# A change to a kernel

A Trainium2 kernel in raw Bass. Each change is traced through the code before it is run; then its result is given, and at the end why.

## The inputs

From the reference program:

~~~python
kernel_name = 'mk_xattn_ffn_d2_seqx_r8_b82d88'
~~~

The reference program's inputs, by name, type and shape:

~~~text
x: float32 [1, 1024, 128]
ctx_1024: float32 [1, 6404, 128]
L0_xattn_ln_m_g: float32 [128]
L0_xattn_ln_m_b: float32 [128]
L0_xattn_ln_l_g: float32 [128]
L0_xattn_ln_l_b: float32 [128]
L0_xattn_Wq: float32 [128, 1024]
L0_xattn_Wkv: float32 [128, 2048]
L0_xattn_Wout: float32 [1024, 128]
L0_ffn_controller: float32 [128, 32, 4]
L0_ffn_f1: float32 [128, 32, 4, 32]
L0_ffn_bias: float32 [32, 4, 32]
L0_ffn_f2: float32 [32, 4, 32, 128]
L1_xattn_w_cq: float32 [128]
L1_xattn_b_cq: float32 []
L1_xattn_w_c: float32 [128]
L1_xattn_b_c: float32 []
L1_xattn_w_q: float32 [128]
L1_xattn_b_q: float32 []
L1_xattn_W_l: float32 [128, 512]
L1_xattn_b_l: float32 [128]
L1_ffn_Wc: float32 [128, 32, 4]
L1_ffn_bc: float32 [32, 4]
L1_ffn_W1: float32 [32, 4, 128, 32]
L1_ffn_b1: float32 [32, 4, 32]
L1_ffn_W2: float32 [32, 4, 128, 32]
L1_ffn_b2: float32 [32, 4, 128]
~~~

## The kernel

This version passes the check below. Parts that the changes do not touch are left out, as marked.

~~~python
# ... lines 1 to 3 stand in the diff
F32 = mybir.dt.float32
F16 = mybir.dt.float16
BF16 = mybir.dt.bfloat16
ALU = mybir.AluOpType
ACT = mybir.ActivationFunctionType
AX = mybir.AxisListType
P = 128
TOKENS, CONTEXT, D = 1024, 6404, 128
TOKEN_TILES = TOKENS // P
CTX_TILES = CONTEXT // P
CTX_ROWS = CTX_TILES * P
TAIL = CONTEXT - CTX_ROWS
EPS = 1e-5
HEADS, DH = 16, 64
INNER = HEADS * DH
KEYS = CONTEXT + TOKENS
FULL_TILES = CTX_TILES + TOKEN_TILES
KEY_TILES = FULL_TILES + 1
LATENT_COL = CTX_TILES * P
BANK = 512
K_CHUNKS = -(-KEYS // BANK)
VCOLS = 2 * DH + 1
HALF = TOKENS // 2
PAIRS = FULL_TILES // 2
UNITS = 2 * (PAIRS + 1)
# ... lines 29 to 35 left out
class Steps:
    def __init__(self, engine, sem):
        self.engine, self.sem, self.count = engine, sem, 0
    def done(self, instruction):
        instruction.then_inc(self.sem, 1)
        self.count += 1
    def link(self, instruction):
        self.done(instruction)
        self.engine.wait_ge(self.sem, self.count)
class Scope(ExitStack):
# ... lines 46 to 49 left out
    def sb(self, name, shape, dtype=F32):
        return self.enter_context(self.nc.sbuf_tensor(f"{self.name}_{name}", shape, dtype))
    def ps(self, name, shape, dtype=F32):
        return self.enter_context(self.nc.psum_tensor(f"{self.name}_{name}", shape, dtype))
    def sem(self, name):
        sem = self.nc.alloc_semaphore(name=f"{self.name}_{name}")
# ... lines 56 to 73 left out
def norm_moments(dve, steps, ns, lo, hi, n=P):
    st = ns.stats
    a, b, var, mean = (t[0:n, lo:hi] for t in (ns.a, ns.b, ns.var, ns.mean))
    steps.done(dve.tensor_tensor(a, st[0:n, lo:hi, 1], st[0:n, lo:hi, 4], op=ALU.add))
    steps.done(dve.tensor_tensor(b, st[0:n, lo:hi, 1], st[0:n, lo:hi, 4], op=ALU.subtract))
    steps.link(dve.tensor_tensor(var, st[0:n, lo:hi, 2], st[0:n, lo:hi, 5], op=ALU.add))
    steps.done(dve.tensor_scalar(mean, a, 0.5, None, ALU.mult))
    steps.done(dve.tensor_scalar(var, var, 1.0 / D, EPS, ALU.mult, ALU.add))
# ... lines 82 to 94 left out
def normalize(dve, out, in_, ns, t, n=P):
    return dve.tensor_scalar(out, in_, ns.mean[0:n, t:t + 1], ns.rstd[0:n, t:t + 1], ALU.subtract, ALU.mult)
def column(vector):
    return vector.rearrange("(p one) -> p one", one=1)
def spread_columns(a, n):
    return a.rearrange("p (k one) -> p k one", one=1).to_broadcast([a.shape[0], a.shape[1], n])
def stage_prepare(nc, pers, A):
    sc = Scope(nc, "prep", pers.whole)
    with sc:
        ctx = sc.sb("ctx", [P, CTX_TILES, D])
        tail = sc.sb("tail", [TAIL, D])
# ... lines 106 to 109 left out
        NF = 4
        full = sc.sb("full", [P, NF, BANK])
        T = [pers.banks[:, n, :] for n in range(NF)]
# ... lines 113 to 119 left out
        zeroed, ident_ready = sc.sem("zeroed"), sc.sem("ident_ready")
# ... lines 121 to 124 left out
        X, kvh, kvl, ident = pers.X, pers.kvh, pers.kvl, pers.ident
        def tiles_of(c):
            return [t for t in range(4 * c, min(4 * c + 4, KEY_TILES))]
        def width(c):
            return min(BANK, KEYS - c * BANK)
# ... lines 130 to 139 left out
        def _(act):
# ... lines 141 to 146 left out
            for n in range(CL):
                norm_sqrt(act, nk, n * PER, (n + 1) * PER, n + 1)
                if n == CL // 2:
                    act.wait_ge(w_in, 32)
                    act.activation(pers.wk_h[:, :], wkv[:, 0:INNER], ACT.Copy).then_inc(w_high, 1)
                    act.activation(pers.wq_h[:, :], wq[:, :], ACT.Copy).then_inc(w_high, 1)
                    act.activation(pers.wv_h[:, :], wkv[:, INNER:2 * INNER], ACT.Copy).then_inc(w_high, 1)
            norm_sqrt(act, nk, CTX_TILES, CTX_TILES + 1, CL + 1, TAIL)
            act.wait_ge(g_in, 64)
            for c in range(K_CHUNKS):
                act.wait_ge(transposed, c + 1)
                if c >= NF:
                    act.wait_ge(low_ready, c - NF + 1)
                w = width(c)
                parts = []
                for t in tiles_of(c):
                    n = TAIL if t == FULL_TILES else P
                    kind = 2 if CTX_TILES <= t < FULL_TILES else 0
# ... lines 165 to 169 left out
                for o0, o1, kind in parts:
                    g, b = gains[:, kind:kind + 1], gains[:, kind + 1:kind + 2]
                    last = act.activation(full[:, c % NF, o0:o1], T[c % NF][:, o0:o1], ACT.Identity, bias=b, scale=g)
                    if o1 == w:
                        last.then_inc(full_ready, 1)
                    last = act.activation(kvh[:, c * BANK + o0:c * BANK + o1], T[c % NF][:, o0:o1], ACT.Identity,
# ... lines 176 to 179 left out
        def _(pool):
            pool.memset(ident[:, :], 0.0).then_inc(zeroed, 1)
            pool.wait_ge(zeroed, 1)
            pool.affine_select(out=ident[:, :], in_=ident[:, :], compare_op=ALU.not_equal, fill=1.0, base=0,
                               pattern=[[-1, P]], channel_multiplier=1).then_inc(ident_ready, 1)
            pool.wait_ge(w_high, 3)
            pool.tensor_tensor(pers.wk_l[:, :], wkv[:, 0:INNER], pers.wk_h[:, :], op=ALU.subtract).then_inc(w_done, 1)
            pool.tensor_tensor(pers.wq_l[:, :], wq[:, :], pers.wq_h[:, :], op=ALU.subtract).then_inc(w_done, 1)
            pool.tensor_tensor(pers.wv_l[:, :], wkv[:, INNER:2 * INNER], pers.wv_h[:, :], op=ALU.subtract)\
                .then_inc(w_done, 1)
        @block.vector
        def _(dve):
# ... lines 192 to 213 left out
            steps.link(dve.bn_stats(nk.stats[0:TAIL, CTX_TILES, :], tail[:, :]))
            norm_moments(dve, steps, nk, CTX_TILES, CTX_TILES + 1, TAIL)
            norm_rstd(dve, steps, nk, 0, CTX_TILES, CL)
            norm_rstd(dve, steps, nk, CTX_TILES, CTX_TILES + 1, CL + 1, TAIL)
            def low_parts(c):
                dve.wait_ge(full_ready, c + 1)
                dve.wait_ge(high_ready, c + 1)
                k = slice(c * BANK, c * BANK + width(c))
                dve.tensor_tensor(kvl[:, k], full[:, c % NF, 0:width(c)], kvh[:, k], op=ALU.subtract)\
                   .then_inc(low_ready, 1)
            for c in range(K_CHUNKS):
                for t in tiles_of(c):
                    if t < CTX_TILES:
                        i = normalize(dve, ctx[:, t, :], ctx[:, t, :], nk, t)
                    elif t < FULL_TILES:
                        i = normalize(dve, lat[:, t - CTX_TILES, :], lat[:, t - CTX_TILES, :], nl, t - CTX_TILES)
                    else:
                        i = normalize(dve, tail[:, :], tail[:, :], nk, CTX_TILES, TAIL)
# ... lines 232 to 234 left out
            low_parts(K_CHUNKS - 2)
            low_parts(K_CHUNKS - 1)
        @block.tensor
        def _(pe):
            pe.wait_ge(ident_ready, 1)
            for c in range(K_CHUNKS):
                if c >= NF:
                    pe.wait_ge(high_ready, c - NF + 1)
                for t in tiles_of(c):
                    pe.wait_ge(tile_ready, t + 1)
                    n = TAIL if t == FULL_TILES else P
                    src = ctx[:, t, :] if t < CTX_TILES else lat[:, t - CTX_TILES, :] if t < FULL_TILES else tail[:, :]
                    last = pe.transpose(T[c % NF][:, (t % 4) * P:(t % 4) * P + n], src, ident[0:n, 0:n])
                last.then_inc(transposed, 1)
# ... lines 249 to 256 stand in the diff
        NP, NL = 3, 3
        prob = [sc.sb(f"prob{n}", [P, 2 * BANK]) for n in range(NP)]
        prob_low = [sc.sb(f"prob_low{n}", [P, 2 * BANK], F16) for n in range(NL)]
        NR = 2
        stage_h = [sc.sb(f"stage_h{n}", [P, BANK], F16) for n in range(NR)]
# ... lines 262 to 268 stand in the diff
        spare = sc.sb("spare", [P, 10])
        k_high = nc.dram_tensor("k_high", (INNER, KEYS), F16, kind="Internal").ap()
        k_low = nc.dram_tensor("k_low", (INNER, KEYS), F16, kind="Internal").ap()
        q_high = nc.dram_tensor("q_high", (INNER, TOKENS), F16, kind="Internal").ap()
        q_low = nc.dram_tensor("q_low", (INNER, TOKENS), F16, kind="Internal").ap()
        v_all = nc.dram_tensor("v_all", (HEADS * P, KEY_TILES * VCOLS), F16, kind="Internal").ap()
        S = [pers.banks[:, 2 * n:2 * n + 2, :].rearrange("p b q -> p (b q)") for n in range(2)]
        X = [pers.banks[:, 4 + n, :] for n in range(2)]
# ... lines 277 to 286 stand in the diff
        first_out = [sc.sem(f"first_out{n}") for n in range(NF)]
        first_copied, first_high = sc.sem("first_copied"), sc.sem("first_high")
        k_in, q_in, v_in = ([sc.sem(f"{n}_in{e}") for e in range(2)] for n in "kqv")
        kvh, kvl, ident, att = pers.kvh, pers.kvl, pers.ident, pers.att
# ... lines 291 to 296 stand in the diff
        OFFSET = 24
        Q_TASKS, KQ_TASKS = 2, 2 + K_CHUNKS
        V_TASKS = -(-KEY_TILES // 4)
        TASKS = KQ_TASKS + V_TASKS
        TASK_STEP = 3
        BACK_AT, FRONT_AT = 26, 56
        EARLY = 2 * (UNITS - OFFSET)
        FIRST_ORDER = [(j, c) for c in range(K_CHUNKS) for j in range(4)]
        FIRST_ORDER += [(4, c) for c in range(EARLY - len(FIRST_ORDER))]
        def dyn(i, size=1):
            return slice(i, i + size)
        def kwidth(c):
            return min(BANK, KEYS - c * BANK)
        def task_at(e, g):
            n = g // TASK_STEP
            if g % TASK_STEP or n >= (V_TASKS if e else KQ_TASKS):
                return None
            return KQ_TASKS + n if e else n
        def twidth(n):
            return BANK if n < Q_TASKS else kwidth(n - Q_TASKS)
        def vtiles(n):
            g = n - KQ_TASKS
            return list(range(4 * g, min(4 * g + 4, KEY_TILES)))
        def full_tiles(n):
            return sum(t < FULL_TILES for t in vtiles(n))
        def slots_at(b, e, g):
            n = 2 * ((g - OFFSET) % UNITS)
            return (b, e, n) if g < OFFSET else (b + 1, 1 - e, n)
        def first_place(n):
            if n < Q_TASKS:
                return qc[:, 0, n * BANK:(n + 1) * BANK]
            return kc[:, 0, (n - Q_TASKS) * BANK:(n - Q_TASKS) * BANK + twidth(n)]
        block = sc.enter_context(nc.Block())
        @block.sync
        def _(sp):
            def rows(b):
                return slice(b * DH, (b + 1) * DH)
            def write_kq(i, n, high, low, high_out, low_out):
                sp.wait_ge(y_split, i * TASKS + n + 1)
                r, w = slice(i * P, (i + 1) * P), twidth(n)
                if n < Q_TASKS:
                    oh, ol = (d[r, n * BANK:n * BANK + w] for d in (q_high, q_low))
                else:
                    c = (n - Q_TASKS) * BANK
                    oh, ol = (d[r, c:c + w] for d in (k_high, k_low))
                sp.dma_start(oh, high[:, 0:w]).then_inc(high_out, 16)
                sp.dma_start(ol, low[:, 0:w]).then_inc(low_out, 16)
            def write_v(i, n):
                sp.wait_ge(y_split, i * TASKS + n + 1)
                r, tt = (n - KQ_TASKS) % NR, vtiles(n)
                w = full_tiles(n)
                c = slice(tt[0] * VCOLS, (tt[0] + w) * VCOLS)
                o = v_all[2 * i * P:(2 * i + 2) * P, c].rearrange("(a p) c -> p a c", p=P)
                sp.dma_start(o, stage_v[r][:, :, 0:w, :].rearrange("p a t c -> p a (t c)")).then_inc(v_out[r], 16)
                if w < len(tt):
                    c = slice(FULL_TILES * VCOLS, KEY_TILES * VCOLS)
                    for a in range(2):
                        o = v_all[(2 * i + a) * P:(2 * i + a) * P + TAIL, c]
# ... lines 355 to 371 stand in the diff
                             v_all[m * P:(m + 1) * P, 0:whole]).then_inc(v_in[e], 16)
                sp.dma_start(v[0:TAIL, e, FULL_TILES, :], v_all[m * P:m * P + TAIL, whole:KEY_TILES * VCOLS])\
                  .then_inc(v_in[e], 16)
            for n in range(KQ_TASKS):
                write_kq(0, n, first_place(n), FIRST_LOW[n % NF], first_high, first_out[n % NF])
            sp.wait_ge(first_high, 16 * KQ_TASKS)
            for r in range(NF):
                sp.wait_ge(first_out[r], 16 * len(range(r, KQ_TASKS, NF)))
            half = KEYS // 2
            sp.dma_start(qc[DH:P, 0, :], q_low[rows(0), :]).then_inc(q_in[0], 16)
            sp.dma_start(qd[0:DH, 0, 0:HALF], q_high[rows(0), 0:HALF]).then_inc(q_in[0], 16)
# ... lines 383 to 395 stand in the diff
                for g in range(UNITS):
                    if g == 0 and b + 1 < HEADS:
                        if b:
                            sp.wait_ge(scored, b * UNITS)
                        if b and e:
# ... lines 401 to 409 stand in the diff
                        if n is not None and n < KQ_TASKS:
                            r = n % NR
                            write_kq(i + 1, n, stage_h[r], stage_l[r], kq_out[r], kq_out[r])
                        elif n is not None:
                            write_v(i + 1, n)
                        if e and g == LAST - 8:
                            for r in range(NR):
                                sp.wait_ge(v_out[r], v_writes(i + 2, r))
                            sp.wait_ge(low_done, LOW0 + b * UNITS)
                            load_v(b + 1)
        @block.gpsimd
        def _(pool):
            def first_low(n):
                pool.wait_ge(y_copied, n + 1)
# ... lines 424 to 463 stand in the diff
        @block.tensor
        def _(pe):
            def project_kq(i, n, out):
                wh, wl = (pers.wq_h, pers.wq_l) if n < Q_TASKS else (pers.wk_h, pers.wk_l)
                wh, wl = wh[:, dyn(i * P, P)], wl[:, dyn(i * P, P)]
                c = LATENT_COL + n * BANK if n < Q_TASKS else (n - Q_TASKS) * BANK
                r, o = slice(c, c + twidth(n)), out[:, 0:twidth(n)]
                pe.matmul(o, wh, kvh[:, r], start=True, stop=False)
                pe.matmul(o, wh, kvl[:, r], start=False, stop=False)
                pe.matmul(o, wl, kvh[:, r], start=False, stop=True).then_inc(y_ready, 1)
            def project_v(i, n, out):
                wh, wl = pers.wv_h[:, dyn(i * P, P)], pers.wv_l[:, dyn(i * P, P)]
                for x, t in enumerate(vtiles(n)):
                    k = TAIL if t == FULL_TILES else P
# ... lines 478 to 483 left out
            def project(i, n, out):
                if n < KQ_TASKS:
                    project_kq(i, n, out)
                else:
                    project_v(i, n, out)
            def max_slot(m, e, n, turn):
                j, c = divmod(n, K_CHUNKS)
                if n == 0:
                    pe.wait_ge(q_in[e], 48 * (turn + 1))
                    pe.wait_ge(k_in[e], 48 * (turn + 1))
                pe.wait_ge(max_taken, 2 + m * SLOTS + n - 1)
# ... lines 495 to 505 stand in the diff
                return list(enumerate((2 * p, 2 * p + 1) if p < PAIRS else (FULL_TILES,)))
            def score(b, e, g):
                h, p = divmod(g, SIDE)
                if p == 0:
                    pe.wait_ge(top_placed, 2 * b + h + 1)
# ... lines 511 to 526 stand in the diff
                    for q in range(4):
                        lo = 2 * (x * BANK + q * P)
                        w = prob[g % NP][:, :].bitcast(BF16)[:, lo + 1:lo + 2 * P:2]
                        o = q * (DH + 1)
                        pe.matmul(O[:, o:o + DH + 1], w, v[:, e, t, 0:DH + 1], start=False, stop=False,
                                  skip_group_check=True)
                        last = pe.matmul(O[:, o:o + DH], w, v[:, e, t, DH + 1:VCOLS], start=False, stop=False,
                                         skip_group_check=True)
                last.then_inc(high_done, 1)
            def apply_low(b, e, g):
                pe.wait_ge(low_split, SPLIT0 + b * UNITS + g + 1)
                for i, t in tiles(g):
                    for q in range(4):
                        w = prob_low[g % NL][:, i * BANK + q * P:i * BANK + (q + 1) * P]
# ... lines 541 to 543 left out
                last.then_inc(low_done, 1)
            def side_task(b, e, g, with_max, projecting, i):
                n = task_at(e, g) if projecting else None
                if n is not None:
                    if n in (0, KQ_TASKS):
                        pe.wait_ge(top_placed, 2 * b + 1)
                    elif g - TASK_STEP < BACK_AT < g:
                        pe.wait_ge(top_placed, 2 * b + 2)
                    else:
                        pe.wait_ge(y_split, (i + 1) * TASKS + n)
                    project(i + 1, n, Y)
                elif g == BACK_AT:
                    if projecting:
                        pe.wait_ge(y_split, (i + 1) * TASKS + task_at(e, g - g % TASK_STEP) + 1)
                    spread_top(b, 1)
                elif g == FRONT_AT and with_max:
                    if projecting:
                        pe.wait_ge(y_split, (i + 1) * TASKS + (TASKS if e else KQ_TASKS))
                    spread_top(b + 1, 0)
            def next_score(b, e, g, with_max):
                if g + 2 < UNITS:
                    score(b, e, g + 2)
                elif with_max:
                    score(b + 1, 1 - e, g + 2 - UNITS)
            def head(b, e, with_max, projecting, i):
                for g in range(UNITS):
                    p = g % SIDE
# ... lines 571 to 584 left out
                    if p == PAIRS:
                        apply_low(b, e, g - 1)
                        apply_low(b, e, g)
            pe.wait_ge(constants, 3)
            pe.matmul(O, zeros[:, 0:P], zeros[:, :], start=True, stop=True).then_inc(high_done, HIGH0)
            pe.matmul(O, zeros[:, 0:P], zeros[:, :], start=True, stop=True).then_inc(low_done, LOW0)
            def first_task(n):
                if n >= 4:
                    pe.wait_ge(y_copied, n - 3)
                project(0, n, pers.banks[:, n % 4, :])
            def first_slot(x):
                j, c = FIRST_ORDER[x]
                if j == 0:
                    pe.wait_ge(first_copied, Q_TASKS + c + 1)
                pe.wait_ge(max_taken, 2 + x - 1)
                pe.matmul(X[x % 2][:, 0:kwidth(c)], qc[0:DH, 0, j * P:(j + 1) * P],
# ... lines 601 to 618 stand in the diff
            score(0, 0, 0)
            for x in range(66, 69):
                first_slot(x)
            score(0, 0, 1)
            for x in range(69, EARLY):
                first_slot(x)
            for b in range(HEADS):
                head(b, b % 2, b + 1 < HEADS, b // 2 + 1 < HEADS // 2, b // 2)
        @block.scalar
        def _(act):
# ... lines 629 to 653 stand in the diff
                   .then_inc(top_placed, 1)
            def exp(b, g):
                act.wait_ge(scored, b * UNITS + g + 1)
# ... lines 657 to 663 stand in the diff
            def head(b, e, with_max, projecting, i):
                for g in range(UNITS):
                    if g + 1 < UNITS:
                        exp(b, g + 1)
                    elif with_max:
                        exp(b + 1, 0)
                    n = task_at(e, g) if projecting else None
                    if n is not None:
                        copy_task(i + 1, n)
                    elif g == BACK_AT:
                        place_top(b, e, 1)
                    elif g == FRONT_AT and with_max:
# ... lines 676 to 695 stand in the diff
                    last.then_inc(y_copied, 1)
# ... lines 697 to 703 stand in the diff
        @block.vector
        def _(dve):
            def split_kq(i, n, high, low):
                dve.wait_ge(y_copied, i * TASKS + n + 1)
                w = twidth(n)
                dve.tensor_tensor(low[:, 0:w], Y[:, 0:w], high[:, 0:w], op=ALU.subtract).then_inc(y_split, 1)
            def split_v(i, n, src):
                r = (n - KQ_TASKS) % NR
                dve.wait_ge(y_copied, i * TASKS + n + 1)
                w, st = full_tiles(n), stage_v[r]
                for a in range(2):
                    y = src[:, 0:w * P].rearrange("p (t a d) -> p a t d", a=2, d=DH)[:, a, :, :]
                    last = dve.tensor_tensor(st[:, a, 0:w, DH + 1:VCOLS], y, st[:, a, 0:w, 0:DH], op=ALU.subtract)
                if w < len(vtiles(n)):
                    y = src[0:TAIL, w * P:(w + 1) * P].rearrange("p (a d) -> p a d", d=DH)
                    last = dve.tensor_tensor(st[0:TAIL, :, w, DH + 1:VCOLS], y, st[0:TAIL, :, w, 0:DH], op=ALU.subtract)
                last.then_inc(y_split, 1)
            def split_task(i, n):
                if n < KQ_TASKS:
                    split_kq(i, n, stage_h[n % NR], stage_l[n % NR])
                else:
                    split_v(i, n, Y)
            def take(m, n):
                j, c = divmod(n, K_CHUNKS)
                dve.wait_ge(max_scored, m * SLOTS + n + 1)
                dve.tensor_reduce(part[:, j, c:c + 1], X[n % 2][:, 0:kwidth(c)], axis=AX.X, op=ALU.max)\
                   .then_inc(max_taken, 1)
            def finish_max(m, half):
                dve.wait_ge(max_taken, 2 + m * SLOTS + (half + 1) * (SLOTS // 2))
                dve.tensor_reduce(top[:, 4 * half:4 * half + 4], part[:, 4 * half:4 * half + 4, :], axis=AX.X, op=ALU.max)\
                   .then_inc(top_ready, 1)
            def normalize_half(b, h):
                dve.wait_ge(low_done, LOW0 + b * UNITS + (h + 1) * SIDE)
                sums = O.rearrange("p (j c) -> p j c", c=DH + 1)
                dve.reciprocal(rden[:, :], sums[:, :, DH]).then_inc(inverted, 1)
                dve.wait_ge(inverted, 2 * b + h + 1)
                o = att[:, 4 * h:4 * h + 4, dyn(b * DH, DH)]
                dve.tensor_tensor(o, sums[:, :, 0:DH], spread_columns(rden[:, :], DH), op=ALU.mult)\
                   .then_inc(normalized, 1)
            def head(b, e, with_max, projecting, i):
                for g in range(UNITS):
# ... lines 745 to 750 left out
                        split_task(i + 1, t)
                    if slots:
                        take(m, n + 1)
                        if n + 2 in (SLOTS // 2, SLOTS):
                            finish_max(m, 0 if n + 2 < SLOTS else 1)
                    if g % SIDE == PAIRS:
                        normalize_half(b, g // SIDE)
            dve.memset(zeros[:, :], 0.0).then_inc(constants, 1)
            dve.memset(spare[:, 1:2], 0.0).then_inc(normalized, NORM0)
            dve.memset(spare[:, 2:3], 0.0).then_inc(max_taken, 2)
            for r in range(NR):
# ... lines 762 to 767 stand in the diff
                   .then_inc(max_taken, 1)
                if x + 1 == SLOTS // 2:
                    finish_max(0, 0)
            for b in range(HEADS):
                head(b, b % 2, b + 1 < HEADS, b // 2 + 1 < HEADS // 2, b // 2)
def stage_attention_out(nc, pers, A):
    sc = Scope(nc, "wout", pers.whole)
    KT = HEADS * DH // P
    with sc:
        wout = sc.sb("w", [P, KT, D])
        att_t = [sc.sb(f"att_t{n}", [P, KT, P]) for n in range(2)]
        T = [pers.banks[:, 2 * n:2 * n + 2, :].rearrange("p b (k q) -> p (b k) q", q=P) for n in range(2)]
        Y = [pers.banks[:, 4 + n, 0:D] for n in range(2)]
        w_in, transposed, front_copied, back_copied, multiplied, added = (
            sc.sem(n) for n in ("w_in", "transposed", "front_copied", "back_copied", "multiplied", "added"))
        X, att, ident = pers.X, pers.att, pers.ident
# ... lines 784 to 788 left out
        def _(pe):
            def transpose(j):
# ... lines 791 to 793 left out
                for k in range(KT):
                    last = pe.transpose(T[j % 2][:, k, :], att[:, j, k * P:(k + 1) * P], ident[:, :])
# ... lines 796 to 798 left out
            for j in range(TOKEN_TILES):
# ... lines 800 to 805 left out
                for k in range(KT):
                    last = pe.matmul(Y[j % 2][:, :], att_t[j % 2][:, k, :], wout[:, k, :], start=k == 0,
                                     stop=k == KT - 1)
                last.then_inc(multiplied, 1)
        def copy(eng, j, half):
# ... lines 811 to 813 left out
            k = slice(half * KT // 2, (half + 1) * KT // 2)
            return att_t[j % 2][:, k, :], T[j % 2][:, k, :]
        @block.scalar
        def _(act):
            for j in range(TOKEN_TILES):
                o, i = copy(act, j, 0)
                act.activation(o, i, ACT.Copy).then_inc(front_copied, 1)
        @block.vector
        def _(dve):
            for j in range(TOKEN_TILES + 1):
# ... lines 824 to 826 left out
                if j >= 1:
                    dve.wait_ge(multiplied, j)
                    dve.tensor_tensor(X[:, j - 1, :], Y[(j - 1) % 2][:, :], X[:, j - 1, :], op=ALU.add)\
                       .then_inc(added, 1)
def stage_experts(nc, pers, A, name, layer, out=None, ahead=None):
    sc = Scope(nc, name, pers.whole)
    second = layer == 1
    W = P // GROUP
    with sc:
# ... lines 836 to 859 left out
        names = ("control_in up_in down_in bias_in tie_ready vec normalized transposed copied scored picked "
# ... lines 861 to 863 left out
                 "returned added stored").split()
        s = {x: sc.sem(x) for x in names}
        X, ident = pers.X, pers.ident
# ... lines 867 to 898 left out
        def _(act):
# ... lines 900 to 905 left out
            for i in range(2):
                act.wait_ge(s["transposed"], i + 1)
                act.activation(n_t[:, i * BANK:(i + 1) * BANK], B[i][:, :], ACT.Copy).then_inc(s["copied"], 1)
            act.wait_ge(s["bias_transposed"], 1)
            act.activation(up_bias_t[:, :], B[6][:, 0:EXPERTS], ACT.Copy).then_inc(s["bias_copied"], 1)
            if second:
                for k in range(EXPERTS // W):
                    act.wait_ge(s["down_transposed"], k + 1)
                    act.activation(down[:, 4 * k:4 * k + 4, :], B[6 + k % 2][:, :].rearrange("p (e d) -> p e d", d=D),
                                   ACT.Copy).then_inc(s["down_copied"], 1)
            act.wait_ge(s["pick_zeroed"], 1)
            for i in range(2):
                act.wait_ge(s["pick_transposed"], i + 1)
                for g in range(W):
                    r = slice(g * GROUP, (g + 1) * GROUP)
                    last = act.activation(pick[r, 4 * i:4 * i + 4, g, :],
                                          B[i][r, :].rearrange("p (t c) -> p t c", c=ES), ACT.Copy)
# ... lines 923 to 929 left out
            for k in range(EXPERTS // W):
                act.wait_ge(s["down_done"], k + 1)
                act.activation(result_t[:, k * 4 * SETS:(k + 1) * 4 * SETS, :],
                               B[k % 4][:, :].rearrange("p (c g) -> p c g", g=GROUPS), ACT.Copy)\
                   .then_inc(s["down_read"], 1)
        @block.vector
        def _(dve):
# ... lines 937 to 942 left out
            for t in range(TOKEN_TILES):
                normalize(dve, n[:, t, :], X[:, t, :], ns, t).then_inc(s["normalized"], 1)
# ... lines 945 to 948 left out
            tied = tie[:, :].rearrange("p (one t) -> p one t", one=1).to_broadcast([P, H, GROUP])
# ... lines 950 to 974 left out
            for k in range(GROUPS // 4):
# ... lines 976 to 978 left out
                if second:
                    if k == 0:
                        dve.wait_ge(s["bias_in"], 32)
                    b = down_bias[:, :].rearrange("p (one d) -> p one d", one=1).to_broadcast([P, 4, D])
# ... lines 983 to 991 left out
        def _(pe):
            for t in range(TOKEN_TILES):
                pe.wait_ge(s["normalized"], t + 1)
                last = pe.transpose(B[t // 4][:, (t % 4) * P:(t % 4 + 1) * P], n[:, t, :], ident[:, :])
# ... lines 996 to 998 left out
            for i in range(2):
                pe.wait_ge(s["copied"], i + 1)
                pe.matmul(B[2 + i][:, :], control[:, :], n_t[:, i * BANK:(i + 1) * BANK], start=True, stop=True)\
                  .then_inc(s["scored"], 1)
            pe.wait_ge(s["bias_in"], 32 if second else 16)
            pe.transpose(B[6][:, 0:EXPERTS], up_bias[:, :], ident[0:EXPERTS, 0:EXPERTS]).then_inc(s["bias_transposed"], 1)
            if second:
                pe.wait_ge(pers.next_in, 32)
                for k in range(EXPERTS // W):
# ... lines 1008 to 1010 left out
                    for e in range(4):
                        last = pe.transpose(B[6 + k % 2][:, e * P:(e + 1) * P], down_raw[:, 4 * k + e, :], ident[:, :])
                    last.then_inc(s["down_transposed"], 1)
            for i in range(2):
                pe.wait_ge(s["picked"], i + 1)
                for t in range(4 * i, 4 * i + 4):
                    last = pe.transpose(B[i][:, (t % 4) * P:(t % 4 + 1) * P],
                                        pick_t[:, :, :].rearrange("p g t -> p (g t)")[:, t * P:(t + 1) * P], ident[:, :])
# ... lines 1019 to 1065 left out
def stage_cross(nc, pers, A):
    sc = Scope(nc, "cross", pers.whole)
# ... lines 1068 to 1073 left out
    with sc:
# ... lines 1075 to 1091 left out
        top = sc.sb("top", [P, TOKEN_TILES])
# ... lines 1093 to 1122 left out
        X, ident = pers.X, pers.ident
# ... lines 1124 to 1128 left out
        def rows(t):
            return TAIL if t == CTX_TILES else P
# ... lines 1131 to 1152 left out
        def _(act):
# ... lines 1154 to 1160 left out
            for i in range(2):
                act.wait_ge(s["transposed"], i + 1)
                act.activation(c_t[:, i * BANK:(i + 1) * BANK], B[i][:, :], ACT.Copy).then_inc(s["copied"], 1)
            act.wait_ge(s["m_ready"], 1)
            act.activation(m_h[:, :], m_t[:, :], ACT.Copy).then_inc(s["m_high"], 1)
            act.wait_ge(pers.ctx_in, 32)
            act.activation(ctx_h[0:TAIL, CTX_TILES, :], tail[:, :], ACT.Copy).then_inc(s["rows_high"], 1)
            for k in range(QC):
# ... lines 1169 to 1172 left out
                act.activation(ctx_h[:, t, :], ctx[:, t, :], ACT.Copy).then_inc(s["rows_high"], 1)
            act.wait_ge(s["wl_transposed"], 1)
            act.activation(wl_t[:, :, :].rearrange("p k o -> p (k o)"), B[6][:, :], ACT.Copy).then_inc(s["wl_copied"], 1)
# ... lines 1176 to 1196 left out
            for i in range(2):
                act.wait_ge(s["c2q_transposed"], i + 1)
                act.activation(c2q_t[:, i * BANK:(i + 1) * BANK], B[i][:, :], ACT.Copy).then_inc(s["c2q_copied"], 1)
        @block.vector
        def _(dve):
# ... lines 1202 to 1207 left out
            for t in range(TOKEN_TILES):
                normalize(dve, c[:, t, :], X[:, t, :], ns, t).then_inc(s["normalized"], 1)
# ... lines 1210 to 1216 left out
            dve.tensor_tensor(m_l[:, :], m_t[:, :], m_h[:, :], op=ALU.subtract).then_inc(s["m_split"], 1)
# ... lines 1218 to 1229 left out
            def tile_max(i):
                dve.wait_ge(s["stored"], (i + 1) * QC)
                steps.link(dve.tensor_reduce(top[:, i:i + 1], chunk_max[:, :], axis=AX.X, op=ALU.max))
                dve.tensor_scalar(neg_top[:, i:i + 1], top[:, i:i + 1], -1.0, None, ALU.mult).then_inc(s["max_ready"], 1)
# ... lines 1234 to 1289 left out
        def _(pe):
            for t in range(TOKEN_TILES):
                pe.wait_ge(s["normalized"], t + 1)
# ... lines 1293 to 1343 left out
            for k in range(QC):
                if k >= 3:
                    pe.wait_ge(s["q_split"], k - 2)
                for t in tiles_of(k):
                    n = rows(t)
                    src = ctx[:, t, :] if t < CTX_TILES else tail[:, :]
# ... lines 1350 to 1369 left out
            pe.transpose(B[4][0:1, 0:P], level_max[:, :], ident[:, :]).then_inc(s["row_ready"], 1)
# ... lines 1371 to 1394 left out
        self.ident = sc.sb("ident", [P, P])
# ... lines 1396 to 1460 left out
~~~

## The check

Each version is built for the chip and then run in the instruction-level simulator with its race detector on. The run must end, and the outputs must be finite and agree with the reference within bounds. A version can fail by a data race, a semaphore race, a deadlock, NaN or inf, wrong values, a read of memory that it has not written, or a refusal by the build. The simulator fills memory that was never written with NaN and refuses most reads of bytes that still belong to an earlier tile.

## Change 1, to the kernel above

~~~diff
--- before.py
+++ after.py
@@ -1,3 +1,4 @@
+import struct
 from contextlib import ExitStack
 import concourse.bass as bass
 from concourse import mybir
@@ -249,8 +250,8 @@
 def stage_attention(nc, pers, A):
     sc = Scope(nc, "att", pers.whole)
     with sc:
-        kc = sc.sb("kc", [P, 2, KEYS], F16)
-        kd = sc.sb("kd", [P, 2, KEYS], F16)
+        kc = sc.sb("kc", [P, 2, KEY_TILES * P], F16)
+        kd = sc.sb("kd", [P, 2, KEY_TILES * P], F16)
         v = sc.sb("v", [P, 2, KEY_TILES, VCOLS], F16)
         qc = sc.sb("qc", [P, 2, TOKENS], F16)
         qd = sc.sb("qd", [P, 2, TOKENS], F16)
@@ -262,7 +263,8 @@
         stage_l = [sc.sb(f"stage_l{n}", [P, BANK], F16) for n in range(NR)]
         stage_v = [sc.sb(f"stage_v{n}", [P, 2, 4, VCOLS], F16) for n in range(NR)]
         part = sc.sb("part", [P, TOKEN_TILES, K_CHUNKS])
-        top = sc.sb("top", [P, TOKEN_TILES])
+        top = sc.sb("top", [P, TOKEN_TILES], F16)
+        ident_h = sc.sb("ident_h", [P, P], F16)
         rden = sc.sb("rden", [P, 4])
         zeros = sc.sb("zeros", [P, 4 * (DH + 1)], F16)
         warm = sc.sb("warm", [1, 1])
@@ -277,10 +279,11 @@
         Y = pers.banks[:, 6, :]
         O = pers.banks[:, 7, 0:4 * (DH + 1)]
         names = ("y_ready y_copied y_split constants filled scored exp_done low_split high_done low_done "
-                 "max_scored max_taken top_ready top_spread top_placed inverted normalized tail_ready").split()
+                 "max_scored max_taken top_ready top_spread top_placed inverted normalized tail_ready v_ready kd_ready ident_ready").split()
         s = {n: sc.sem(n) for n in names}
         (y_ready, y_copied, y_split, constants, filled, scored, exp_done, low_split, high_done, low_done,
-         max_scored, max_taken, top_ready, top_spread, top_placed, inverted, normalized, tail_ready) = (s[n] for n in names)
+         max_scored, max_taken, top_ready, top_spread, top_placed, inverted, normalized, tail_ready,
+         v_ready, kd_ready, ident_ready) = (s[n] for n in names)
         kq_out = [sc.sem(f"kq_out{n}") for n in range(NR)]
         v_out = [sc.sem(f"v_out{n}") for n in range(NR)]
         NF = 8
@@ -291,6 +294,7 @@
         FIRST_FULL = [att[:, n, 0:BANK] for n in range(NF)]
         FIRST_LOW = [att[:, n, BANK:BANK + BANK // 2].bitcast(F16) for n in range(NF)]
         EXP0, HIGH0, LOW0, SPLIT0, NORM0, OUT0 = 2, 3, 3, 3, 1, 32
+        MEAN_PAIR = struct.unpack('f', struct.pack('2e', 1.0 / DH, 1.0 / DH))[0]
         SIDE = PAIRS + 1
         LAST = UNITS - 1
         SLOTS = TOKEN_TILES * K_CHUNKS
@@ -355,17 +359,17 @@
                         sp.dma_start(o, stage_v[r][0:TAIL, a, w, :]).then_inc(v_out[r], 16)
             def v_writes(i, r):
                 tasks = [n for n in range(KQ_TASKS, TASKS) if (n - KQ_TASKS) % NR == r]
-                return OUT0 + 16 * i * sum(1 if full_tiles(n) == len(vtiles(n)) else 3 for n in tasks)
+                return OUT0 + 16 * (i - 1) * sum(1 if full_tiles(n) == len(vtiles(n)) else 3 for n in tasks)
             def kq_writes(i, r):
                 return OUT0 + 32 * (i - 1) * len(range(r, KQ_TASKS, NR))
             def load_kq(m):
                 e = m % 2
-                sp.dma_start(kc[0:DH, e, :], k_high[rows(m), :]).then_inc(k_in[e], 16)
-                sp.dma_start(kc[DH:P, e, :], k_high[rows(m), :]).then_inc(k_in[e], 16)
+                sp.dma_start(kc[0:DH, e, 0:KEYS], k_high[rows(m), :]).then_inc(k_in[e], 16)
+                sp.dma_start(kc[DH:P, e, 0:KEYS], k_high[rows(m), :]).then_inc(k_in[e], 16)
                 sp.dma_start(qc[0:DH, e, :], q_high[rows(m), :]).then_inc(q_in[e], 16)
                 sp.dma_start(qc[DH:P, e, :], q_low[rows(m), :]).then_inc(q_in[e], 16)
                 sp.dma_start(qd[0:DH, e, :], q_high[rows(m), :]).then_inc(q_in[e], 16)
-                sp.dma_start(kd[0:DH, e, :], k_low[rows(m), :]).then_inc(k_in[e], 16)
+                sp.dma_start(kd[0:DH, e, 0:KEYS], k_low[rows(m), :]).then_inc(k_in[e], 16)
             def load_v(m):
                 e, whole = m % 2, FULL_TILES * VCOLS
                 sp.dma_start(v[:, e, 0:FULL_TILES, :].rearrange("p t c -> p (t c)"),
@@ -383,13 +387,7 @@
             sp.dma_start(qd[0:DH, 0, HALF:TOKENS], q_high[rows(0), HALF:TOKENS]).then_inc(q_in[0], 16)
             sp.dma_start(kc[DH:P, 0, 0:half], k_high[rows(0), 0:half]).then_inc(k_in[0], 16)
             sp.dma_start(kc[DH:P, 0, half:KEYS], k_high[rows(0), half:KEYS]).then_inc(k_in[0], 16)
-            sp.dma_start(kd[0:DH, 0, :], k_low[rows(0), :]).then_inc(k_in[0], 16)
-            for n in range(KQ_TASKS, TASKS):
-                write_v(0, n)
-            for r in range(NR):
-                sp.wait_ge(v_out[r], v_writes(1, r))
-            sp.wait_ge(filled, 3)
-            load_v(0)
+            sp.dma_start(kd[0:DH, 0, 0:KEYS], k_low[rows(0), :]).then_inc(k_in[0], 16)
             for b in range(HEADS):
                 i, e = divmod(b, 2)
                 projecting = i + 1 < HEADS // 2
@@ -401,9 +399,8 @@
                             for r in range(NR):
                                 sp.wait_ge(kq_out[r], kq_writes(i + 2, r))
                         load_kq(b + 1)
-                        if not e:
-                            if b:
-                                sp.wait_ge(low_done, LOW0 + b * UNITS)
+                        if b and not e:
+                            sp.wait_ge(low_done, LOW0 + b * UNITS)
                             load_v(b + 1)
                     if projecting:
                         n = task_at(e, g)
@@ -424,40 +421,48 @@
                 full = FIRST_FULL[n % NF]
                 if n < KQ_TASKS:
                     w = twidth(n)
+                    if n >= NF:
+                        pool.wait_ge(first_out[n % NF], 16 * (n // NF))
                     pool.tensor_tensor(FIRST_LOW[n % NF][:, 0:w], full[:, 0:w], first_place(n), op=ALU.subtract)\
                         .then_inc(y_split, 1)
                     return
-                w, st = full_tiles(n), stage_v[(n - KQ_TASKS) % NR]
+                t0, w = vtiles(n)[0], full_tiles(n)
                 for a in range(2):
                     y = full[:, 0:w * P].rearrange("p (t a d) -> p a t d", a=2, d=DH)[:, a, :, :]
-                    last = pool.tensor_tensor(st[:, a, 0:w, DH + 1:VCOLS], y, st[:, a, 0:w, 0:DH], op=ALU.subtract)
+                    last = pool.tensor_tensor(v[:, a, t0:t0 + w, DH + 1:VCOLS], y, v[:, a, t0:t0 + w, 0:DH],
+                                              op=ALU.subtract)
                 if w < len(vtiles(n)):
                     last.then_inc(tail_ready, 1)
                     pool.wait_ge(tail_ready, 1)
                     y = full[0:TAIL, w * P:(w + 1) * P].rearrange("p (a d) -> p a d", d=DH)
-                    last = pool.tensor_tensor(st[0:TAIL, :, w, DH + 1:VCOLS], y, st[0:TAIL, :, w, 0:DH], op=ALU.subtract)
+                    last = pool.tensor_tensor(v[0:TAIL, :, FULL_TILES, DH + 1:VCOLS], y,
+                                              v[0:TAIL, :, FULL_TILES, 0:DH], op=ALU.subtract)
                 last.then_inc(y_split, 1)
             pool.memset(spare[:, 0:1], 0.0).then_inc(low_split, SPLIT0)
+            pool.memset(kd[DH:P, 1, 0:KEYS].bitcast(F32), MEAN_PAIR).then_inc(kd_ready, 1)
+            for n in range(Q_TASKS):
+                first_low(n)
+            pool.memset(v[:, :, FULL_TILES, :], 0.0).then_inc(filled, 1)
+            pool.wait_ge(filled, 1)
+            pool.memset(v[:, :, 0:FULL_TILES, DH:DH + 1], 1.0).then_inc(v_ready, 1)
+            pool.memset(v[0:TAIL, :, FULL_TILES, DH:DH + 1], 1.0).then_inc(v_ready, 1)
+            for n in range(Q_TASKS, TASKS):
+                if n == KQ_TASKS:
+                    pool.wait_ge(v_ready, 2)
+                first_low(n)
             for r in range(NR):
-                pool.memset(stage_v[r][:, :, :, :], 1.0).then_inc(filled, 1)
-            pool.memset(v[:, :, FULL_TILES, :], 0.0).then_inc(filled, 1)
-            pool.wait_ge(filled, 3)
-            for n in range(TASKS):
-                first_low(n)
-            pool.wait_ge(y_split, TASKS)
-            pool.memset(kd[DH:P, :, :], 1.0 / DH).then_inc(filled, 1)
-            pool.wait_ge(filled, 4)
+                pool.memset(stage_v[r][:, :, :, :], 1.0).then_inc(v_ready, 1)
             def head(b):
                 for g in range(UNITS):
                     pool.wait_ge(exp_done, EXP0 + b * UNITS + g + 1)
                     pool.wait_ge(low_done, LOW0 + b * UNITS + g - 2)
                     if g % SIDE == 0:
                         pool.wait_ge(low_split, SPLIT0 + b * UNITS + g)
-                    n, w = (TAIL, BANK) if g % SIDE == PAIRS else (P, 2 * BANK)
-                    p = prob[g % NP][0:n, :]
+                    w = BANK if g % SIDE == PAIRS else 2 * BANK
+                    p = prob[g % NP][:, :]
                     if g % SIDE == PAIRS:
                         pool.wait_ge(low_split, SPLIT0 + b * UNITS + g)
-                    pool.tensor_tensor(prob_low[g % NL][0:n, 0:w], p[:, 0:w], p.bitcast(BF16)[:, 1:2 * w:2],
+                    pool.tensor_tensor(prob_low[g % NL][:, 0:w], p[:, 0:w], p.bitcast(BF16)[:, 1:2 * w:2],
                                        op=ALU.subtract).then_inc(low_split, 1)
             for b in range(HEADS):
                 head(b)
@@ -495,11 +500,13 @@
                 pe.matmul(X[n % 2][:, 0:kwidth(c)], qc[:, e, j * P:(j + 1) * P],
                           kc[:, e, c * BANK:c * BANK + kwidth(c)], start=True, stop=True).then_inc(max_scored, 1)
             def spread_top(m, half):
+                if m == half == 0:
+                    pe.wait_ge(ident_ready, 1)
                 pe.wait_ge(top_ready, 2 * m + half + 1)
                 for x in range(4):
-                    o = Y[DH:P, x * P:(x + 1) * P]
+                    o = Y[:, x * P:(x + 1) * P]
                     j = 4 * half + x
-                    last = pe.matmul(o, top[:, j:j + 1].to_broadcast([P, DH]), ident[:, :], start=True, stop=True)
+                    last = pe.matmul(o, top[:, j:j + 1].to_broadcast([P, P]), ident_h[:, :], start=True, stop=True)
                 last.then_inc(top_spread, 1)
             def tiles(g):
                 p = g % SIDE
@@ -511,16 +518,17 @@
                 pe.wait_ge(exp_done, EXP0 + b * UNITS + g - 1)
                 q = slice(h * HALF, (h + 1) * HALF)
                 for i, t in tiles(g):
-                    n = TAIL if t == FULL_TILES else P
-                    o = S[g % 2][0:n, i * BANK:(i + 1) * BANK]
-                    pe.matmul(o, kc[:, e, t * P:t * P + n], qc[:, e, q], start=True, stop=False)
-                    last = pe.matmul(o, kd[:, e, t * P:t * P + n], qd[:, e, q], start=False, stop=True)
+                    o = S[g % 2][:, i * BANK:(i + 1) * BANK]
+                    pe.matmul(o, kc[:, e, t * P:(t + 1) * P], qc[:, e, q], start=True, stop=False)
+                    last = pe.matmul(o, kd[:, e, t * P:(t + 1) * P], qd[:, e, q], start=False, stop=True)
                 last.then_inc(scored, 1)
             def apply_high(b, e, g, i):
                 pe.wait_ge(exp_done, EXP0 + b * UNITS + g + 1)
                 if g % SIDE == 0:
-                    if g == 0:
-                        pe.wait_ge(v_in[e], 32 * (i + 1))
+                    if g == 0 and i:
+                        pe.wait_ge(v_in[e], 32 * i)
+                    elif g == 0:
+                        pe.wait_ge(y_split, TASKS)
                     pe.wait_ge(normalized, NORM0 + 2 * b + g // SIDE)
                     pe.matmul(O, zeros[:, 0:P], zeros[:, :], start=True, stop=False, skip_group_check=True)
                 for x, t in tiles(g):
@@ -601,18 +609,18 @@
                           kc[0:DH, 0, c * BANK:c * BANK + kwidth(c)], start=True, stop=True).then_inc(max_scored, 1)
             for n in range(4):
                 first_task(n)
-            for c in range(K_CHUNKS):
-                for n in (4 + 2 * c, 5 + 2 * c):
-                    if n < TASKS:
-                        first_task(n)
-                for x in range(4 * c, 4 * c + 4):
+            for n in range(4, 4 + SLOTS // 4):
+                if n < TASKS:
+                    first_task(n)
+                for x in (2 * n - 8, 2 * n - 7):
                     first_slot(x)
             for x in (60, 61):
                 first_slot(x)
             spread_top(0, 0)
             for x in range(62, 66):
                 first_slot(x)
-            pe.wait_ge(filled, 4)
+            pe.wait_ge(kd_ready, 2)
+            pe.wait_ge(constants, 5)
             pe.wait_ge(y_copied, TASKS)
             pe.wait_ge(q_in[0], 48)
             pe.wait_ge(k_in[0], 48)
@@ -629,25 +637,27 @@
             def copy_kq(i, n, src, dst):
                 act.wait_ge(y_ready, i * TASKS + n + 1)
                 act.activation(dst[:, 0:twidth(n)], src[:, 0:twidth(n)], ACT.Copy).then_inc(y_copied, 1)
-            def copy_v(i, n, src, done):
+            def copy_v(i, n, src):
                 r = (n - KQ_TASKS) % NR
                 act.wait_ge(y_ready, i * TASKS + n + 1)
-                act.wait_ge(v_out[r], OUT0 + 16 * (i * len(range(r, V_TASKS, NR)) + (n - KQ_TASKS) // NR)
-                            + (32 * i if r == (V_TASKS - 1) % NR else 0))
+                if i == 1 and n < KQ_TASKS + NR:
+                    act.wait_ge(v_ready, 2 + NR)
+                act.wait_ge(v_out[r], OUT0 + 16 * ((i - 1) * len(range(r, V_TASKS, NR)) + (n - KQ_TASKS) // NR)
+                            + (32 * (i - 1) if r == (V_TASKS - 1) % NR else 0))
                 w = full_tiles(n)
                 last = act.activation(stage_v[r][:, :, 0:w, 0:DH],
                                       src[:, 0:w * P].rearrange("p (t a d) -> p a t d", a=2, d=DH), ACT.Copy)
                 if w < len(vtiles(n)):
                     last = act.activation(stage_v[r][0:TAIL, :, w, 0:DH],
                                           src[0:TAIL, w * P:(w + 1) * P].rearrange("p (a d) -> p a d", d=DH), ACT.Copy)
-                last.then_inc(done, 1)
+                last.then_inc(y_copied, 1)
             def copy_task(i, n):
                 if n < KQ_TASKS:
                     r = n % NR
                     act.wait_ge(kq_out[r], OUT0 + 32 * ((i - 1) * len(range(r, KQ_TASKS, NR)) + n // NR))
                     copy_kq(i, n, Y, stage_h[r])
                 else:
-                    copy_v(i, n, Y, y_copied)
+                    copy_v(i, n, Y)
             def place_top(m, e, half):
                 act.wait_ge(top_spread, 2 * m + half + 1)
                 act.activation(qd[DH:P, e, half * HALF:(half + 1) * HALF], Y[DH:P, :], ACT.Copy, scale=-1.0, bias=LIFT)\
@@ -657,7 +667,7 @@
                 act.wait_ge(high_done, HIGH0 + b * UNITS + g - 2)
                 act.wait_ge(low_split, SPLIT0 + b * UNITS + g - 2)
                 if g % SIDE == PAIRS:
-                    o, i = prob[g % NP][0:TAIL, 0:BANK], S[g % 2][0:TAIL, 0:BANK]
+                    o, i = prob[g % NP][:, 0:BANK], S[g % 2][:, 0:BANK]
                 else:
                     o, i = prob[g % NP][:, :], S[g % 2][:, :]
                 act.activation(o, i, ACT.Exp, scale=SCALE).then_inc(exp_done, 1)
@@ -676,20 +686,25 @@
                         place_top(b + 1, 1 - e, 0)
             act.wait_ge(constants, 1)
             act.activation(warm[:, :], zeros[0:1, 0:1], ACT.Exp).then_inc(exp_done, EXP0)
-            act.wait_ge(filled, 2)
+            act.activation(ident_h[:, :], ident[:, :], ACT.Copy).then_inc(ident_ready, 1)
             for n in range(TASKS):
-                if n >= KQ_TASKS + NF:
+                if n >= NF:
                     act.wait_ge(y_split, n - NF + 1)
-                elif n >= NF:
-                    act.wait_ge(first_out[n % NF], 16 * (n // NF))
                 act.wait_ge(y_ready, n + 1)
                 src, full = pers.banks[:, n % 4, :], FIRST_FULL[n % NF]
                 if n < KQ_TASKS:
                     act.activation(first_place(n), src[:, 0:twidth(n)], ACT.Copy).then_inc(first_copied, 1)
                     act.activation(full[:, 0:twidth(n)], src[:, 0:twidth(n)], ACT.Copy).then_inc(y_copied, 1)
                 else:
-                    copy_v(0, n, src, first_copied)
-                    w = full_tiles(n) * P
+                    t0, w = vtiles(n)[0], full_tiles(n)
+                    last = act.activation(v[:, :, t0:t0 + w, 0:DH],
+                                          src[:, 0:w * P].rearrange("p (t a d) -> p a t d", a=2, d=DH), ACT.Copy)
+                    if w < len(vtiles(n)):
+                        act.wait_ge(filled, 1)
+                        last = act.activation(v[0:TAIL, :, FULL_TILES, 0:DH],
+                                              src[0:TAIL, w * P:(w + 1) * P].rearrange("p (a d) -> p a d", d=DH), ACT.Copy)
+                    last.then_inc(first_copied, 1)
+                    w *= P
                     last = act.activation(full[:, 0:w], src[:, 0:w], ACT.Copy)
                     if full_tiles(n) < len(vtiles(n)):
                         last = act.activation(full[0:TAIL, w:w + P], src[0:TAIL, w:w + P], ACT.Copy)
@@ -697,7 +712,6 @@
             place_top(0, 0, 0)
             for r in range(NF):
                 act.wait_ge(first_out[r], 16 * len(range(r, KQ_TASKS, NF)))
-            act.wait_ge(y_split, TASKS)
             exp(0, 0)
             for b in range(HEADS):
                 head(b, b % 2, b + 1 < HEADS, b // 2 + 1 < HEADS // 2, b // 2)
@@ -762,6 +776,9 @@
                 dve.memset(spare[:, 4 + r:5 + r], 0.0).then_inc(kq_out[r], OUT0)
                 dve.memset(spare[:, 6 + r:7 + r], 0.0).then_inc(v_out[r], OUT0)
             dve.memset(spare[:, 8:9], 0.0).then_inc(constants, 2)
+            for k in (kc, kd):
+                dve.memset(k[:, :, KEYS:KEY_TILES * P].bitcast(F32), 0.0).then_inc(constants, 1)
+            dve.memset(kd[DH:P, 0, 0:KEYS].bitcast(F32), MEAN_PAIR).then_inc(kd_ready, 1)
             for x, (j, c) in enumerate(FIRST_ORDER):
                 dve.wait_ge(max_scored, x + 1)
                 dve.tensor_reduce(part[:, j, c:c + 1], X[x % 2][:, 0:kwidth(c)], axis=AX.X, op=ALU.max)\
~~~

### Trace

1. Hunks in order.
- `import struct`, for `MEAN_PAIR`.
- `kc`, `kd` widen from KEYS=7428 to 59·128=7552 columns.
- `top` becomes F16; new `ident_h`; new semaphores `v_ready`, `kd_ready`, `ident_ready`.
- `v_writes` uses `i - 1`; loads are sliced to `0:KEYS`.
- SP drops `write_v(0, n)`, its `v_out` and `filled` waits, `load_v(0)` and `load_v(1)`.
- Pool: waits `first_out` before `FIRST_LOW`; writes low parts straight into `v`; memsets reordered; tail unit on 128 partitions.
- PE: `spread_top` writes all of `Y` from F16 operands; `score` on 128 columns; `apply_high` waits; first tasks reordered; `filled` replaced by `kd_ready`, `constants`.
- ACT: `copy_v` counts; tail `exp` on 128 partitions; first V copies go into `v`; first-loop waits changed; `act.wait_ge(y_split, TASKS)` removed.
- DVE: memsets of the `kc`/`kd` padding and of `kd[DH:P, 0]`.

2. Constants. FULL_TILES=58, KEY_TILES=59, TAIL=4, K_CHUNKS=15, PAIRS=29, SIDE=30, UNITS=60, KQ_TASKS=17, V_TASKS=15, TASKS=32, SLOTS=120, EARLY=72, NF=8, NP=3.

3. Space. Each of `kc`, `kd` grows by 124·2·2=496 bytes, `ident_h` adds 256. The persistent allocations are left out, so no total can be formed.

4. V counts. For r=0 the tasks are 17,19,…,31: seven at 16 and task 31 (two full tiles plus tail) at 48, 160 in all; r=1 gives 112. `v_writes(2, 0)`=32+160=192 after pair 1 is written. In `copy_v(2, 17)`: 32+16·8+32=192. At i=1, n=19: 32+16=48, one write. The counts agree. `v_in[e]`: the first load of `v[:, 1]` is head 3 at b=2 and of `v[:, 0]` head 2 at b=1, g=51; each adds 32, and head pair i waits `32 * i`.

5. Who fills `v` for heads 0 and 1? ACT writes columns 0:64, Pool memsets column 64 and writes 65:129. The tail tile is zeroed whole by the `filled` memset; ACT's tail copy stands behind `act.wait_ge(filled, 1)`, Pool's ones and low parts behind `pool.wait_ge(filled, 1)`. PE's first read is behind `pe.wait_ge(y_split, TASKS)`, and Pool passes `pool.wait_ge(v_ready, 2)` before task 17. At that wait only the two ones-memsets can have incremented, since the `stage_v` memsets come later in Pool's stream. ACT's `v_ready >= 4` needs all four increments.

6. Padding keys. Columns 7428:7552 of `kc` and `kd` are zero on all partitions, ordered by `constants >= 5` (1+2+1+1, the full total). Byte offset 14856 and row 15104 are multiples of 4, so the F32 view is aligned. A padded key scores 0, exp gives 1, and `v` rows 4:128 of tile 58 are zero, ones column included, so it adds nothing. The earlier waits `constants >= 3` and `>= 1` can now be reached by five units in place of three; the PSUM — Partial Sum Buffer page of the Trainium skill states VectorE's queue is strict FIFO, and the two new increments are issued last on it.

7. `kd[DH:P]`. Pool fills e=1, DVE e=0, both to 1/64 packed twice; `pe.wait_ge(kd_ready, 2)` precedes `score(0, 0, 0)`. DMAs touch only `kd[0:DH]`.

8. F16 `top`. The shift is per query and multiplies numerator and denominator alike, so rounding cancels. Both matmul operands are F16; `ident_h` is read behind `pe.wait_ge(ident_ready, 1)`. `Y[0:DH]` is newly written, under the waits that already guarded `Y[DH:P]` in bank 6.

9. First PE loop. n runs 4..33, slots 0..59. Slot x with x%4=0 needs `first_copied >= 2+c+1`, c=x/4, issued at n=4+2c, when task c+2 is already issued. Cycle test: task n needs ACT copy n−4, ACT n needs Pool n−8, Pool n needs the DMA of n−8, which needs Pool n−8. All point backwards.

10. `FIRST_LOW` reuse. Pool task 8 waits `first_out[0] >= 16`, task 16 waits 32. `FIRST_FULL` overwrite at n=8 waits `y_split >= 1`, Pool's read of task 0.

11. The removed `act.wait_ge(y_split, TASKS)`, first as a guard on `att`. `normalize_half(0, 0)` overwrites `att`, which holds `FIRST_FULL`. It waits `low_done`, from `apply_low`, behind `apply_high(0, 0, 0)` and its `y_split >= 32`. Pool's reads are finished by then.

12. The same removed line as a guard on the counter `y_split`. Pool supplies increments 1..32; DVE's `split_kq` supplies 33 onward. Can DVE's first increment arrive before Pool's 32nd?
- `side_task(0, 0, 0)`: `task_at` gives n=0, the only wait is `pe.wait_ge(top_placed, 1)`, then `project(1, 0, Y)` makes `y_ready` 33. `place_top(0, 0, 0)` depends on `top_spread`, not on Pool's tasks 24..31.
- ACT in `head`, g=0: `exp(0, 1)` waits `low_split >= 3+0+1-2 = 2`, met by Pool's opening memset (+3). `copy_task(1, 0)` waits `kq_out[0] >= 32`, preset, and `y_ready >= 33`; `y_copied` becomes 33.
- DVE `split_kq(1, 0)` waits only `y_copied >= 33` and increments `y_split`.
ACT's last `y_split` wait is now at n=31: 31−8+1=24. Before, ACT held at 32 ahead of `exp(0, 0)`, so ACT's `exp(0, 1)` and `copy_task(1, 0)` and DVE's `split_kq(1, 0)` followed Pool's last increment.

13. Does PE close it? It does if `apply_high(b, e, 0, i)`, with its new `y_split >= 32` wait, is issued before `side_task` at g=0. That order is in lines 571 to 584, left out. If `side_task` comes first and nothing in the left-out lines orders them, Pool's tasks 24..31 are unordered against DVE's increment: `y_split` can read 32 with 31 from Pool and one from DVE, so `pe.wait_ge(y_split, TASKS)` passes with the tail low part of `v` unwritten. If `apply_high` comes first, the projection follows all 32 Pool increments and the chain is closed.

14. ACT running ahead of Pool otherwise. `exp(0, 0)` and `exp(0, 1)` write `prob[0]`, `prob[1]`, never read before. `exp(0, 2)` waits `low_split >= 3`, also preset, and writes `prob[2]`, fresh. `exp(0, 3)` needs 4, Pool's first split, which stands behind all of `first_low`. `prob_low` is now written on 128 partitions at the tail, from rows `exp` fills.

15. `stage_v` memsets precede ACT's first use through `v_ready >= 4`; DVE's `split_v` and SP's `write_v` follow `y_copied` and `y_split`.

16. Weighing. Counts, fills, padding and banks close on printed lines. One exposure remains: the mixing of Pool and DVE increments on `y_split`, which may be a semaphore race if `side_task` precedes `apply_high` at g=0. The printed lines do not fix that order. They do show a new wait for the same value, `pe.wait_ge(y_split, TASKS)`, placed at g=0 of head 0, which covers the case in at least one of the two orders and covers every read of `v` against Pool's count alone. No fault is certain on the printed lines. The riskiest new access is PE's read of the directly written `v`, closed by that wait. The forecast is a pass, with a semaphore race as the main alternative and SBUF space a minor one.

Verdict before the run: it passes the check (chance of passing: 62 in 100).

### Result

The version failed with a data race.

~~~text
RaceCondition: Serialization hazard (Pool instruction with Q7 core 4 writing SBUF partitions 64-79 then Pool instruction with Q7 core 0 writing SBUF partitions 64-79): the earlier instruction is Pool instruction #11 and engine Pool is only synchronized with Pool instructions through #10 when the current instruction issues; two Q7 cores both reading, or both writing, the same 16 SBUF partitions at the same time can corrupt data and hang the Pool engine (seen on trn2 hardware). Make the Pool engine wait for the earlier instruction's completion before it issues the current one.
Earlier instruction:
I-1446 :  PL Memset out=[dt.float32@att_spare_set:[[10, 128], [1, 1]]] mode=Const constant=0  update:S[att_low_split]+=3
Current instruction:
I-1447 :  PL Memset out=[dt.float32@att_kd_set+487104:[[7552, 64], [1, 3714]]] mode=Const constant=603988992  update:S[att_kd_ready]++1
~~~

## Trying a fix

The message pairs two Pool writes: #11, the `att_spare_set` memset, where core 4 writes partitions 64-79, and the `att_kd_set` memset, where core 0 writes the same ones. Pool counts its cores from the operand's start partition: `spare[:, 0:1]` starts at 0, `kd[DH:P, 1, 0:KEYS]` at 64. Change 1 put the second directly behind the first, and Pool is synchronized only through #10. The removed code waited for `y_split` before its `kd` memset and for `filled` after it. The same slip follows: `first_low(0)` writes `FIRST_LOW` from partition 0 without waiting for the `kd` memset. This repair gives Pool a completion wait on both sides. Before it, `low_split` at `SPLIT0` names the spare memset alone. After it, `kd_ready` needs 2, since DVE's increment could satisfy 1.

~~~diff
--- before.py
+++ after.py
@@ -440,5 +440,7 @@
                 last.then_inc(y_split, 1)
             pool.memset(spare[:, 0:1], 0.0).then_inc(low_split, SPLIT0)
+            pool.wait_ge(low_split, SPLIT0)
             pool.memset(kd[DH:P, 1, 0:KEYS].bitcast(F32), MEAN_PAIR).then_inc(kd_ready, 1)
+            pool.wait_ge(kd_ready, 2)
             for n in range(Q_TASKS):
                 first_low(n)
~~~

Each wait requires completion of the Pool memset before it, so the core mapping can change safely on both sides. The other printed Pool operands in this stage start at partition 0. DVE's `kd_ready` memset precedes its first maximum wait and does not depend on Pool, so 2 is reachable without a cycle. No storage or total changes. The main remaining risk is a hidden `y_split` race, which may depend on the left-out order in PE's `head`; a pass is somewhat likelier. Chance of passing: 69 in 100.

The patched version passed the check.

The pass confirms that the two waits together clear the check; neither was run alone, and the patched version was not run on a chip. They cure the fault by putting a completion wait on each side of the `kd` memset. `pool.wait_ge(kd_ready, 2)` also holds `first_low(0)` for DVE's memset of `kd[DH:P, 0, 0:KEYS]`, an overlap given up that a semaphore raised by Pool alone would keep. The feared `y_split` race was not reported.

## Why change 1 failed

The rule that decides the case comes from the message: two Q7 cores must not both write, or both read, the same 16 SBUF partitions at once, even in different tensors. The Trainium skill's GPSIMD Engine Reference states that consecutive Pool instructions are no barrier between cores. Before the change, `pool.wait_ge(y_split, TASKS)` and `pool.wait_ge(filled, 4)` fenced the `kd[DH:P, :, :]` memset. The message says that this can corrupt data and hang the Pool engine, as seen on trn2.

The trace in hindsight. Step 7 fell short: "Pool fills e=1, DVE e=0 ... `pe.wait_ge(kd_ready, 2)` precedes `score(0, 0, 0)`." Those statements hold, but the step never compared the moved memset with its Pool neighbours. The diff prints it directly under the 128-partition `spare` memset, and prints the removal of both waits around the old one. Step 1 reduced this to "memsets reordered", and step 12 met the `spare` memset only as a counter.

Step 16's "No fault is certain on the printed lines" is therefore false, and so is its "One exposure remains": the unfenced Pool pair was another. Its claim that "fills" close on printed lines fails as well, since the `kd` fill had no fence on either side.

The trace's own suspicion, mixed Pool and DVE increments on `y_split` in steps 12 and 13, was not the cause: the patched version also lacks `act.wait_ge(y_split, TASKS)`, and the check raised nothing there.

To carry over. When a change moves or adds a Pool compute instruction, or removes a wait between two of them, compare the start partitions and partition ranges of their operands, even on other tensors. Where both operands are read or both are written, the ranges overlap and the starts differ, different cores serve the same partitions; confirm that a wait or an explicit drain on Pool covers the earlier one's completion before it issues the later one.
